# A change to a kernel

A Trainium2 kernel in raw Bass. Each change is traced through the code before it is run; then its result is given, and at the end why.

## The inputs

From the reference program:

~~~python
kernel_name = 'mk_adj_preln_d1_adj_256_1eaeac'
_drawn_inputs = setup_inputs
def setup_inputs(seed: int = 0):
    np.random.seed(seed)
    _w = jnp.asarray
    def _rec_inputs():
        import jax
        import jax.numpy as jnp
        _gk = jax.random.key(seed)
        x = -0.0005207 + 1.001 * jax.random.normal(jax.random.fold_in(_gk, 1), (8, 2048, 256), jnp.float32)
        _w = (1.0 + jnp.arange(2048, dtype=jnp.float32)) ** -0.5
        _w = _w / _w.mean()
        _pij = jnp.clip(0.00390625 * _w[:, None] * _w[None, :], 0.0, 1.0)
        _a = jax.random.uniform(jax.random.fold_in(_gk, 2), (8, 2048, 2048)) < _pij
        adj = _a.astype(jnp.int32)
        return x, adj
    x, adj = _rec_inputs()
    def _L0_gnn_setup():
        import jax, jax.numpy as jnp
        import numpy as np
        B, N, D = (8, 1024, 256)
        H, HO = (4, 64)
        T = 5
        NEG = -1000000000.0
        EPS = 1e-06
        key = jax.random.key(seed)
        ks = jax.random.split(key, 6)
        nodes_embed = jax.random.normal(ks[0], (B, N, D), dtype=jnp.float32)
        node_adj = jax.random.randint(ks[1], (B, N, N), 0, T + 1)
        W = jax.random.normal(ks[2], (H, D, HO), dtype=jnp.float32) * (1.0 / np.sqrt(D))
        a_src = jax.random.normal(ks[3], (H, T, HO), dtype=jnp.float32) * 0.1
        a_dst = jax.random.normal(ks[4], (H, T, HO), dtype=jnp.float32) * 0.1
        bias = jnp.zeros((H, HO), dtype=jnp.float32)
        ln_gamma = jnp.ones((H, HO), dtype=jnp.float32)
        ln_beta = jnp.zeros((H, HO), dtype=jnp.float32)
        return {'nodes_embed': nodes_embed, 'node_adj': node_adj, 'W': W, 'a_src': a_src, 'a_dst': a_dst, 'bias': bias, 'ln_gamma': ln_gamma, 'ln_beta': ln_beta}
    _L0_gnn_all = _L0_gnn_setup()
    _L0_gnn_in = {k: v for k, v in _L0_gnn_all.items() if k in ('W', 'a_src', 'a_dst', 'bias', 'ln_gamma', 'ln_beta', )}
    del _L0_gnn_all
    return {
        "x": x,
        "adj": adj,
        "L0_gnn_W": _L0_gnn_in["W"],
        "L0_gnn_a_src": _L0_gnn_in["a_src"],
        "L0_gnn_a_dst": _L0_gnn_in["a_dst"],
        "L0_gnn_bias": _L0_gnn_in["bias"],
        "L0_gnn_ln_gamma": _L0_gnn_in["ln_gamma"],
        "L0_gnn_ln_beta": _L0_gnn_in["ln_beta"],
    }
def setup_inputs(seed=0):
    import zlib
    import numpy as np
    out = dict(_drawn_inputs(seed))
    spreads = {'L0_gnn_bias': (0.0, 0.1), 'L0_gnn_ln_gamma': (1.0, 0.2), 'L0_gnn_ln_beta': (0.0, 0.1)}
    factors = {}
    for name, (base, spread) in spreads.items():
        noise = np.random.default_rng([zlib.crc32(name.encode()), seed]).standard_normal(out[name].shape)
        drawn = base * np.exp(spread * noise) if base else spread * noise
        out[name] = jnp.asarray(drawn.astype(out[name].dtype))
    for name, factor in factors.items():
        out[name] = (out[name] * factor).astype(out[name].dtype)
    return out
~~~

## The kernel

This version passes the check below. Parts that the changes do not touch are left out, as marked.

~~~python
from contextlib import ExitStack
import concourse.bass as bass
from concourse import mybir
P = 128
HEADS, HEAD_DIM, TYPES = 4, 64, 5
DIM = HEADS * HEAD_DIM
KC = DIM // P
AUG = HEAD_DIM + 1
PROJ = 2 * HEADS * TYPES
SRC, DST = 0, HEADS * TYPES
UNIT_TILES = 4
UNIT = UNIT_TILES * P
# ... lines 13 to 17 left out
def done(n):
    return n + START + 1
def freed(n, depth):
    return n + START + 1 - depth
def wait_apart(engine, semaphore, value, passed):
    engine.wait_ge(semaphore, value)
    engine.sem_inc(passed, 1)
def in_pairs(rows):
    return rows.rearrange("(g p e) c -> p g e c", p=P, e=2)
def tile_pairs(sbuf):
    return sbuf.rearrange("p (g e) c -> p g e c", e=2)
# ... lines 29 to 37 left out
def build(nc, x, adj, W, a_src, a_dst, bias, gamma, beta, out):
    batches, nodes, _ = x.shape
    tiles = nodes // P
    all_tiles = batches * tiles
    units = all_tiles // UNIT_TILES
    groups = tiles // 4
    x_rows = x.rearrange("b n d -> (b n) d")
    adj_rows = adj.rearrange("b n m -> (b n) m")
    out_rows = out.rearrange("b n d -> (b n) d")
    h_dram = nc.dram_tensor("h_rows", (batches * nodes, HEADS * AUG), F32).ap()
    uv_dram = nc.dram_tensor("uv_rows", (batches * HEADS * P, tiles * 4 * AUG), F16).ap()
# ... lines 49 to 54 stand in the diff
        def sb(stack, name, shape, dt):
            return stack.enter_context(nc.sbuf_tensor(name, shape, dt))
        def ps(stack, name, shape, dt):
            return stack.enter_context(nc.psum_tensor(name, shape, dt))
        def sem(stack, name):
            return stack.enter_context(nc.semaphore(name))
        eps_row = sb(keep, "eps_row", [1, P], BF16)
        ident32 = sb(keep, "ident32", [P, P], F32)
        bias_b = sb(keep, "bias_b", [P, DIM], F32)
        gamma_b = sb(keep, "gamma_b", [P, DIM], F32)
        beta_b = sb(keep, "beta_b", [P, DIM], F32)
        rho = sb(keep, "rho", [P, all_tiles, HEADS], F32)
        neg_d = sb(keep, "neg_d", [P, batches * HEADS * tiles], F32)
        eps = sb(keep, "eps", [P, 2], F32)
        extremes = sb(keep, "extremes", [P, 3, HEADS], F32)
        any_edge = sb(keep, "any_edge", [P, 2, UNIT // 2], I32)
        verdict = sb(keep, "verdict", [P, 1], I32)
# ... lines 72 to 78 stand in the diff
            stats = sb(early, "stats", [P, tiles, 6], F32)
            x_loaded = [sem(early, f"x_loaded{q}") for q in (0, 1)]
            setup_block(nc, sb, ps, sem, W, a_src, a_dst, bias, gamma, beta, wx, eps_row, ident32,
                        bias_b, gamma_b, beta_b, eps, extremes, any_edge, x_rows, xt, x_loaded,
# ... lines 83 to 92 stand in the diff
def setup_block(nc, sb, ps, sem, W, a_src, a_dst, bias, gamma, beta, wx, eps_row, ident32,
                bias_b, gamma_b, beta_b, eps, extremes, any_edge, x_rows, xt, x_loaded, stats):
    tiles = xt[0].shape[1]
    with ExitStack() as s:
# ... lines 97 to 104 left out
        with nc.Block() as block:
            @block.sync
            def _(sp):
                for h in range(HEADS):
                    sp.dma_start(wx[:, :, h * HEAD_DIM:(h + 1) * HEAD_DIM],
                                 W[h].rearrange("(k p) e -> p k e", p=P)).then_inc(loaded, 16)
                last_batch = x_rows[x_rows.shape[0] - tiles * P:, :]
                sp.dma_start(tile_pairs(xt[0][:]), in_pairs(last_batch)).then_inc(x_loaded[0], 16)
                sp.wait_ge(a_clear, 1)
                for first, a in ((SRC, a_src), (DST, a_dst)):
                    for h in range(HEADS):
                        row, col = (h % 2) * HEAD_DIM, first + h * TYPES
                        with nc.allow_non_contiguous_dma(reason="1280 numbers, once"):
                            sp.dma_start(a_t[row:row + HEAD_DIM, h // 2, col:col + TYPES],
                                         a[h].rearrange("t e -> e t")).then_inc(a_loaded, 16)
                for row, to in ((bias, bias_b), (gamma, gamma_b), (beta, beta_b)):
                    flat = row.rearrange("h e -> (h e)").rearrange("(o n) -> o n", o=1)
                    sp.dma_start(to[:, :], flat.to_broadcast([P, DIM])).then_inc(broadcast, 16)
                sp.wait_ge(broadcast, 48)
            @block.gpsimd
            def _(pool):
                nc.gpsimd.memset(a_t[:], 0.0).then_inc(a_clear, 1)
                nc.gpsimd.memset(eps[:, 0:1], LN_EPS)
                nc.gpsimd.memset(eps[:, 1:2], HEAD_EPS)
                nc.gpsimd.memset(extremes[:], 0.0)
                nc.gpsimd.memset(any_edge[:], 0)
# ... lines 131 to 154 left out
            def _(dve):
                dve.wait_ge(transposed, 1)
                nc.vector.tensor_copy(w_t[:], w_ps[:]).then_inc(w_ready, 1)
                dve.wait_ge(x_loaded[0], 16)
                for t in range(tiles):
                    nc.vector.bn_stats(stats[:, t, :], xt[0][:, t, :])
                dve.wait_ge(projected, 1)
# ... lines 162 to 174 stand in the diff
        score = [sb(s, f"score{q}", [P, tiles, PROJ], F32) for q in (0, 1)]
        scoreT = [sb(s, f"scoreT{q}", [PROJ, span], F32) for q in (0, 1)]
        mean_var = sb(s, "mean_var", [P, tiles, 2], F32)
# ... lines 178 to 180 left out
        normed = [sb(s, f"normed{i}", [P, DIM], F32) for i in range(4)]
# ... lines 182 to 189 left out
        batch_max = sb(s, "batch_max", [P, 3, HEADS], F32)
        pair_max = sb(s, "pair_max", [P, pairs, HEADS], F32)
        t_ps = [ps(s, f"t_ps{i}", [P, KC, 2 * P], F32) for i in (0, 1)]
# ... lines 193 to 199 stand in the diff
        t_copied, h_made, h_copied = sem(s, "t_copied"), sem(s, "h_made"), sem(s, "h_copied")
        e_copied, sT_made, sT_copied = sem(s, "e_copied"), sem(s, "sT_made"), sem(s, "sT_copied")
        pairs_added, sum_made, sum_copied = (sem(s, "pairs_added"), sem(s, "sum_made"),
# ... lines 203 to 208 left out
        sum_stored, passed = sem(s, "sum_stored"), sem(s, "passed")
# ... lines 210 to 231 left out
        with nc.Block() as block:
            @block.gpsimd
            def _(pool):
                for one in (stats_done, mv_done, dev_done, rstd_done, shift_done, normed_done,
# ... lines 236 to 238 left out
                    pool.sem_inc(one, START)
                for one in (*x_loaded, *rows_stored, *uv_stored, sum_stored, *at_loaded):
                    pool.sem_inc(one, 16 * START)
                nc.gpsimd.memset(hsum[:, 0, :], float(span))
                nc.gpsimd.memset(hsum[:, 1, :], 0.0)
                for q in (0, 1):
                    last = nc.gpsimd.memset(haug[q][:, :, :, HEAD_DIM:AUG], 1.0)
                last.then_inc(ones_made, 1)
# ... lines 247 to 251 left out
                def slots(b, q):
                    if not is_at(b, batches):
                        cast_unit(nc, pool, adj_rows, edge_dram, edge_cast, b, q)
                    for t in range(tiles):
                        at_lo = lagging(b, q, t, HI_LAG, tiles)
                        if at_lo:
# ... lines 258 to 263 stand in the diff
                def load(b, q):
                    rows = in_pairs(x_rows[bass.ds(at(b) * span, span), :])
                    sp.dma_start(tile_pairs(xt[q][:]), rows).then_inc(x_loaded[q], 16)
                def store_uv(b, g):
                    wait_apart(sp, lo_done, done(tiles * b + 4 * g + 3), passed)
                    cols = slice(16 * g * AUG, 16 * (g + 1) * AUG)
                    four = uv_dram[bass.ds(at(b) * (HEADS * P), HEADS * P), cols]
# ... lines 271 to 273 left out
                def store_rows(b, q):
                    rows = bass.ds(at(b) * span, span)
                    wait_apart(sp, h_copied, done(tiles * b + tiles - 1), passed)
                    sp.dma_start(in_pairs(h_dram[rows, :]),
                                 tile_pairs(haug[q][:].rearrange("p t h e -> p t (h e)"))
                                 ).then_inc(rows_stored[q], 16)
                    wait_apart(sp, e_copied, done(tiles * b + tiles - 1), passed)
                    sp.dma_start(in_pairs(score_dram[rows, :]), tile_pairs(score[q][:])
                                 ).then_inc(rows_stored[q], 16)
                    wait_apart(sp, sT_copied, done(groups * b + groups - 1), passed)
                    sp.dma_start(scoreT_dram[:, rows], scoreT[q][:]).then_inc(rows_stored[q], 16)
                def store_sum(b):
                    wait_apart(sp, sum_copied, done(b), passed)
                    sp.dma_start(hsum_dram[bass.ds(at(b), 1), :], hsum[:].rearrange("o l c -> o (l c)")
                                 ).then_inc(sum_stored, 16)
                def slots(b, q):
                    if not (is_at(b, batches - 1) or is_at(b, batches)):
                        wait_apart(sp, normed_done, done(tiles * b - 1), passed)
                        load(b + 1, 1 - q)
                    if is_at(b, batches):
                        for k in range(groups):
                            sp.wait_ge(edge_cast[k % 2], 16 * (k // 2 + 1))
                            turn_unit(sp, edge_dram, at_bytes, at_loaded, k, k)
                    if not is_at(b, 0):
                        store_uv(b - 1, 0)
                        store_rows(b - 1, 1 - q)
                        store_uv(b - 1, 1)
# ... lines 301 to 306 stand in the diff
                for g in range(groups):
                    sp.wait_ge(uv_stored[g], 16 * (START + batches))
                sp.wait_ge(sum_stored, 16 * (START + batches))
            @block.scalar
            def _(act):
                def take_deviation(b):
                    act.wait_ge(mv_done, done(b))
                    act.wait_ge(rstd_done, freed(b, 1))
                    nc.scalar.activation(deviation[:], mean_var[:, :, 1], ACT.Sqrt,
                                         bias=eps[:, 0:1]).then_inc(dev_done, 1)
                def norm(b, q, t):
# ... lines 318 to 320 left out
                    nc.scalar.activation(normed[t % 4][:], xt[q][:, t, :], ACT.Relu,
                                         scale=rstd[q][:, t:t + 1], bias=shift[q][:, t:t + 1]
                                         ).then_inc(normed_done, 1)
                def copy_h(b, q, t):
# ... lines 325 to 327 left out
                    nc.scalar.activation(
                        haug[q][:, t, :, 0:HEAD_DIM],
                        h_ps[t % 4][:, 0:DIM].rearrange("p (h e) -> p h e", h=HEADS),
# ... lines 331 to 338 left out
                def exponentials(b, q, t):
                    act.wait_ge(e_copied, done(tiles * b + t + 3))
                    act.wait_ge(whole_done, freed(tiles * b + t + 3, tiles))
                    for first, scale, to in (
                            (DST, 1.0, u_exp[:, t:t + 4, :]), (DST, 0.01, v_exp[:, t:t + 4, :]),
                            (SRC, 0.99, rho[:, bass.ds(at(b) * tiles + t, 4), :])):
# ... lines 345 to 422 left out
            def _(dve):
                def take_stats(b, q, t):
                    if t == 0:
                        dve.wait_ge(x_loaded[q], 16 * done(b // 2))
# ... lines 427 to 429 left out
                def take_mean_var(b, t):
                    wait_apart(dve, stats_done, done(groups * b + t // 4), passed)
# ... lines 432 to 435 left out
                def invert_deviation(b, q):
                    dve.wait_ge(dev_done, done(b))
                    dve.wait_ge(normed_done, freed(tiles * b, tiles + 1))
                    nc.vector.reciprocal(rstd[q][:], deviation[:]).then_inc(rstd_done, 1)
                def take_shift(b, q):
                    dve.wait_ge(rstd_done, done(b))
# ... lines 442 to 456 left out
                def add_pairs(b, q):
                    wait_apart(dve, t_copied, done(pairs * b + pairs - 1), passed)
# ... lines 459 to 466 left out
                def make_uv(b, q, t):
                    if is_at(b, 0) and t == 0:
                        dve.wait_ge(ones_made, 1)
# ... lines 470 to 488 left out
                def take_sum(b):
                    dve.wait_ge(sum_made, done(b))
                    dve.wait_ge(sum_stored, 16 * (b + START))
                    nc.vector.tensor_copy(heads_of(hsum[:, 0, :])[:, :, 0:HEAD_DIM],
                                          heads_of(sum_ps[0:1, 0:DIM])).then_inc(max_done, 1)
                def take_sum_lo(b):
                    dve.wait_ge(max_done, done(3 * b + 1))
                    nc.vector.tensor_tensor(heads_of(hsum[:, 1, :])[:, :, 0:HEAD_DIM],
                                            heads_of(sum_ps[0:1, 0:DIM]),
                                            heads_of(hsum[:, 0, :])[:, :, 0:HEAD_DIM],
                                            ALU.subtract).then_inc(sum_copied, 1)
                def take_batch_max(b, q):
                    dve.wait_ge(e_copied, done(tiles * b + tiles - 1))
                    dve.wait_ge(max_done, done(3 * b - 1))
                    wait_apart(dve, pair_max_done, done(pairs * b + pairs - 1), passed)
                    nc.vector.tensor_scalar(
                        neg_d[:, bass.ds(at(b) * (HEADS * tiles), HEADS * tiles)].rearrange(
# ... lines 506 to 556 left out
                dve.sem_inc(stats_done, groups)
                for g in range(groups):
                    take_mean_var(0, 4 * g)
# ... lines 560 to 565 stand in the diff
    rows = bass.ds(k * UNIT, UNIT)
    nc.gpsimd.dma_start(edge_dram[rows, :].bitcast(F8), adj_rows[rows, :]).then_inc(edge_cast[parity], 16)
def turn_unit(sp, edge_dram, at_bytes, at_loaded, k, slot):
    sp.dma_start_transpose(at_bytes[slot][:].bitcast(U16),
# ... lines 570 to 576 stand in the diff
    passes = heads * slots
    chunks, halves = tiles // 4, 2
    half_tiles = tiles // halves
# ... lines 580 to 585 stand in the diff
        other = [sb(s, f"other{i}", [P, tiles // 2, 2 * UNIT], U8) for i in (0, 1)]
        uv = [sb(s, f"uv{i}", [P, tiles, 2 * COLS], F16) for i in (0, 1)]
        lone = [sb(s, f"lone{i}", [1, 2, 2, AUG], F16) for i in (0, 1)]
        s_row = [sb(s, f"s_row{i}", [P, span], F32) for i in (0, 1)]
# ... lines 590 to 592 left out
        y = sb(s, "y", [P, tiles, DIM], F32)
# ... lines 594 to 597 left out
        o = sb(s, "o", [P, tiles, HEAD_DIM], F32)
        scaled = sb(s, "scaled", [P, tiles, HEAD_DIM], F32)
        stat = sb(s, "stat", [P, 4, tiles], F32)
        m_ps = [ps(s, f"m_ps{i}", [P, UNIT_TILES, 512], F32) for i in (0, 1)]
        uv_loaded = [sem(s, f"uv_loaded{i}") for i in (0, 1)]
        s_loaded = [sem(s, f"s_loaded{i}") for i in (0, 1)]
        h_loaded, x_loaded, y_stored = sem(s, "h_loaded"), sem(s, "x_in_loaded"), sem(s, "y_stored")
        passed, pe_passed = sem(s, "passed"), sem(s, "pe_passed")
# ... lines 606 to 610 left out
        v_copied = sem(s, "v_copied")
        rden_done, weighted, biased = sem(s, "rden_done"), sem(s, "weighted"), sem(s, "biased")
        h_used, summed, centred = sem(s, "h_used"), sem(s, "summed"), sem(s, "centred")
# ... lines 614 to 620 stand in the diff
            cols = row[:, h * HEAD_DIM:(h + 1) * HEAD_DIM]
            return cols.unsqueeze(1).to_broadcast([P, tiles, HEAD_DIM])
        def of_node(pairs_of_tiles, j):
            return pairs_of_tiles[:, j // 2, :].rearrange("p (i e) -> p i e", e=2)[:, :, j % 2]
        def tile_of(bytes_of_unit, j, it):
            rows = of_node(bytes_of_unit[:].bitcast(F8), j)[:, it // 2 * 2 * P:(it // 2 + 1) * 2 * P]
            return rows.rearrange("p (m o) -> p m o", o=2)[:, :, it % 2]
        def half_words(bytes_of_unit, m):
            return bytes_of_unit[:, m * half_tiles // 2:(m + 1) * half_tiles // 2, :].bitcast(I32)
        with nc.Block() as block:
            @block.gpsimd
# ... lines 632 to 648 stand in the diff
                    return in_pairs(dram[bass.ds(b * span, span), :])
                def load_scores(b, h, q):
                    row = SRC + h * TYPES
                    cols = bass.ds(b * span, span)
                    sp.dma_start(s_row[q][:], scoreT_dram[row:row + 1, cols].to_broadcast([P, span])
                                 ).then_inc(s_loaded[q], 16)
                def load_uv(b, h, q):
                    rows = uv_dram[bass.ds((HEADS * b + h) * P, P), :]
# ... lines 657 to 664 stand in the diff
                    wait_apart(sp, y_done, done(HEADS * b + HEADS - 1), passed)
                    sp.dma_start(batch_rows(out_rows, b), tile_pairs(y[:])).then_inc(y_stored, 16)
                def head_window(b, h, last):
                    n, q = HEADS * b + h, h % 2
                    if not (last and h == HEADS - 1):
                        wait_apart(sp, half_used, done(halves * slots * n - 1), passed)
                        load_uv(b + (h + 1) // HEADS, (h + 1) % HEADS, 1 - q)
                    if not (last and h >= HEADS - 2):
                        wait_apart(sp, bits_done, done(chunks * n + chunks - 1), passed)
                        load_scores(b + (h + 2) // HEADS, (h + 2) % HEADS, q)
# ... lines 675 to 680 stand in the diff
                        load_x(b)
                    if h == HEADS - 1 and not last:
                        for u in range(slots):
                            wait_apart(sp, others_done, done(halves * (slots * n + u) + halves - 1), passed)
                            wait_apart(sp, checked, done(slots * n + u), passed)
                            k = slots * (b + 1) + u
                            wait_apart(sp, edge_cast[u % 2], 16 * (k // 2 + 1), passed)
                            turn_unit(sp, edge_dram, at, at_loaded, k, u)
# ... lines 689 to 704 left out
                sp.wait_ge(y_stored, 16 * (START + batches))
            @block.scalar
            def _(act):
                def take_neg(b, h, n):
# ... lines 709 to 711 left out
                    nc.scalar.activation(neg_now[q][:], neg_d[:, bass.ds(first, tiles)], ACT.Copy
                                         ).then_inc(neg_ready, 1)
                def compare(n, q, j):
                    if j == 0:
                        act.wait_ge(s_loaded[q], 16 * done(n // 2))
# ... lines 717 to 719 left out
                    one = nc.scalar.activation(of_node(bits[q][:].bitcast(I8), j), s_row[q][:], ACT.Sign,
                                               scale=-1.0, bias=neg_now[q][:, j:j + 1])
                    if j % 4 == 3:
                        one.then_inc(bits_done, 1)
# ... lines 724 to 728 left out
                def square(n):
                    act.wait_ge(centred, done(n))
                    nc.scalar.activation(scaled[:], o[:], ACT.Square).then_inc(squared, 1)
                def head_deviation(n):
                    act.wait_ge(var_done, done(n))
                    nc.scalar.activation(stat[:, 2, :], stat[:, 1, :], ACT.Sqrt, bias=eps[:, 1:2],
                                         scale=1.0 / HEAD_DIM).then_inc(dev_done, 1)
# ... lines 736 to 772 left out
            def _(pe):
                def one_pass(p, n, q, u):
                    if u == 0:
                        wait_apart(pe, uv_loaded[q], 32 * (n // 2 + 1) + 16 * START, pe_passed)
# ... lines 777 to 797 left out
            def _(dve):
                def first_bits_by_dve():
                    dve.wait_ge(s_loaded[0], 16 * done(0))
# ... lines 801 to 826 left out
                def evacuate(p, b, u, h):
# ... lines 828 to 830 left out
                    for it in range(UNIT_TILES):
                        sums = m_ps[u % 2][:, it, :]
                        last = nc.vector.scalar_tensor_tensor(
                            out=parts[:, it, :, :].rearrange("p l e -> p (l e)"), in0=sums[:, 0:COLS],
                            scalar=rho_now[:, UNIT_TILES * u + it, h:h + 1], in1=v_part[u % 2][:, it, :],
                            op0=ALU.mult, op1=ALU.add)
                    last.then_inc(evacuated, 1)
                def fold(p, n, u):
# ... lines 839 to 841 left out
                    nc.vector.tensor_tensor(num[:, UNIT_TILES * u:UNIT_TILES * (u + 1), :], parts[:, :, 0, :],
                                            parts[:, :, 1, :], ALU.add).then_inc(folded, 1)
                def invert_sums(n):
                    dve.wait_ge(folded, done(slots * n + slots - 1))
                    nc.vector.reciprocal(rden[:], num[:, :, HEAD_DIM]).then_inc(rden_done, 1)
                def weigh(n):
                    dve.wait_ge(rden_done, done(n))
                    dve.wait_ge(scale_done, done(n - 1))
                    nc.vector.tensor_tensor(o[:], num[:, :, 0:HEAD_DIM], over(rden[:]), ALU.mult
                                            ).then_inc(weighted, 1)
                def add_bias(n, h):
                    dve.wait_ge(weighted, done(n))
                    nc.vector.tensor_tensor(o[:], o[:], row_of_head(bias_b, h), ALU.add).then_inc(biased, 1)
                def relu_add_h(n, b, h):
                    dve.wait_ge(biased, done(n))
                    if h == 0:
                        dve.wait_ge(h_loaded, 16 * done(b))
                    nc.vector.scalar_tensor_tensor(
                        out=o[:], in0=o[:], scalar=0.0, in1=h_own[:, :, h * AUG:h * AUG + HEAD_DIM],
                        op0=ALU.max, op1=ALU.add).then_inc(h_used, 1)
                def head_sum(n):
                    dve.wait_ge(h_used, done(n))
                    nc.vector.tensor_reduce(stat[:, 0, :], o[:], axis=AX.X, op=ALU.add).then_inc(summed, 1)
                def centre(n):
                    dve.wait_ge(summed, done(n))
                    nc.vector.scalar_tensor_tensor(out=o[:], in0=over(stat[:, 0, :]), scalar=1.0 / HEAD_DIM,
                                                   in1=o[:], op0=ALU.mult, op1=ALU.subtract
                                                   ).then_inc(centred, 1)
                def variance(n):
                    dve.wait_ge(squared, done(n))
                    nc.vector.tensor_reduce(stat[:, 1, :], scaled[:], axis=AX.X, op=ALU.add
                                            ).then_inc(var_done, 1)
                def invert_deviation(n):
                    dve.wait_ge(dev_done, done(n))
                    nc.vector.reciprocal(stat[:, 3, :], stat[:, 2, :]).then_inc(rstd_done, 1)
                def scale(n):
                    dve.wait_ge(rstd_done, done(n))
                    nc.vector.scalar_tensor_tensor(out=scaled[:], in0=o[:], scalar=-1.0,
                                                   in1=over(stat[:, 3, :]), op0=ALU.mult,
                                                   op1=ALU.mult).then_inc(scale_done, 1)
                def times_gamma(n, b, h):
                    dve.wait_ge(scale_done, done(n))
                    nc.vector.tensor_tensor(scaled[:], scaled[:], row_of_head(gamma_b, h), ALU.mult
                                            ).then_inc(gamma_done, 1)
                def add_to_y(n, b, h):
                    cols = y[:, :, h * HEAD_DIM:(h + 1) * HEAD_DIM]
# ... lines 888 to 899 stand in the diff
                    p, q = slots * n + u, h % 2
                    before = not (first and h == 0)
                    two_before = not (first and h <= 1)
# ... lines 903 to 908 left out
                    b2, h2 = b - (h <= 1), (h - 2) % HEADS
                    mask_half(p, n, q, u, 0)
                    if u == 1 and two_before:
                        times_gamma(n - 2, b2, h2)
# ... lines 913 to 920 stand in the diff
                    other_half(p, u, 1)
                    check_quarter(p, u, h)
                    if u == 0 and two_before:
                        invert_deviation(n - 2)
                        scale(n - 2)
                    if u == 1 and two_before:
                        add_to_y(n - 2, b2, h2)
# ... lines 928 to 953 left out
                evacuate(passes - 1, batches - 1, slots - 1, HEADS - 1)
                fold(passes - 1, n, slots - 1)
# ... lines 956 to 962 stand in the diff
                centre(n)
                variance(n)
                invert_deviation(n)
# ... lines 966 to 972 stand in the diff
        top_byte = sb(s, "top_byte", [P, 1], F32)
        most = sb(s, "most", [P, 3, HEADS], F32)
# ... lines 975 to 977 left out
        with nc.Block() as block:
            @block.vector
            def _(dve):
                nc.vector.tensor_reduce(byte[:], any_edge[:].bitcast(U8), axis=AX.XY, op=ALU.max
# ... lines 982 to 987 left out
                nc.vector.tensor_scalar(good[:, 4, :], top_byte[:].to_broadcast([P, HEADS]),
# ... lines 989 to 994 left out
            def _(pool):
                pool.wait_ge(summed, 1)
                nc.gpsimd.partition_all_reduce(most[:].rearrange("p a h -> p (a h)"),
                                               extremes[:].rearrange("p a h -> p (a h)"), P,
                                               bass.bass_isa.ReduceOp.max)
                nc.gpsimd.partition_all_reduce(top_byte[:], byte[:], P, bass.bass_isa.ReduceOp.max
                                               ).then_inc(reduced, 1)
def general_block(nc, sb, ps, sem, batches, tiles, all_tiles, x_rows, adj_rows, out_rows, h_dram,
                  score_dram, scoreT_dram, ident32, bias_b, gamma_b, beta_b, eps, verdict):
    span = tiles * P
    with ExitStack() as s:
        edge = sb(s, "g_edge", [P, span], I32)
        target = sb(s, "g_target", [P, TYPES, span], F32)
        match = sb(s, "g_match", [P, span], F32)
        weight = sb(s, "g_weight", [P, span], F32)
        probs_t = sb(s, "g_probs_t", [P, tiles, P], F32)
        h_head = sb(s, "g_h_head", [P, tiles, HEAD_DIM], F32)
        source = sb(s, "g_source", [P, PROJ], F32)
        h_own = sb(s, "g_h_own", [P, DIM], F32)
        x_own = sb(s, "g_x_own", [P, DIM], F32)
# ... lines 1015 to 1017 left out
        o = sb(s, "g_o", [P, DIM], F32)
        sq = sb(s, "g_sq", [P, DIM], F32)
# ... lines 1020 to 1024 left out
        turned, turned_copied, product_done = (sem(s, "g_turned"), sem(s, "g_turned_copied"),
                                               sem(s, "g_product_done"))
        head_done, var_done, dev_done = sem(s, "g_head_done"), sem(s, "g_var_done"), sem(s, "g_dev_done")
        y_done, y_stored, chain = sem(s, "g_y_done"), sem(s, "g_y_stored"), sem(s, "g_chain")
# ... lines 1029 to 1031 left out
        def over_head(t):
            return t.unsqueeze(2).to_broadcast([P, HEADS, HEAD_DIM])
        with nc.Block() as block:
            @block.sync
            def _(sp):
                wrong = sp.value_load(verdict[0:1, 0:1], min_val=0, max_val=1)
                with sp.If(wrong > 0):
                    for one in (head_done, product_done):
                        sp.sem_inc(one, 1)
                    sp.sem_inc(y_stored, 16)
                    with sp.Fori(0, all_tiles) as n:
                        rows = bass.ds(n * P, P)
                        b = n // tiles
                        sp.wait_ge(y_stored, 16 * n + 16)
                        for to, row in ((edge, adj_rows), (source, score_dram), (x_own, x_rows)):
                            sp.dma_start(to[:], row[rows, :]).then_inc(own_loaded, 16)
                        sp.dma_start(by_head(h_own), h_dram[rows, :].rearrange(
                            "p (h e) -> p h e", h=HEADS)[:, :, 0:HEAD_DIM]).then_inc(own_loaded, 16)
                        for h in range(HEADS):
                            sp.wait_ge(head_done, HEADS * n + h + 1)
                            first = DST + h * TYPES
                            sp.dma_start(target[:], scoreT_dram[first:first + TYPES,
                                                                bass.ds(b * span, span)]
                                         .rearrange("(o t) n -> o t n", o=1)
                                         .to_broadcast([P, TYPES, span])).then_inc(head_loaded, 16)
# ... lines 1057 to 1059 left out
                        sp.wait_ge(y_done, n + 1)
                        sp.dma_start(out_rows[rows, :], o[:]).then_inc(y_stored, 16)
                    sp.wait_ge(y_stored, 16 * all_tiles + 16)
                sp.nop()
            @block.scalar
            def _(act):
                wrong = act.value_load(verdict[0:1, 0:1], min_val=0, max_val=1)
                with act.If(wrong > 0):
                    with act.Fori(0, all_tiles) as n:
                        for h in range(HEADS):
# ... lines 1070 to 1072 left out
                            act.wait_ge(turned, HEADS * n + h + 1)
                            for quarter in range(tiles // 4):
                                cols = slice(4 * quarter, 4 * quarter + 4)
                                last = nc.scalar.activation(probs_t[:, cols, :], t_ps[:, cols, :], ACT.Copy)
                            last.then_inc(turned_copied, 1)
                        act.wait_ge(var_done, n + 1)
                        nc.scalar.activation(hstat[:, 2, :], hstat[:, 1, :], ACT.Sqrt, bias=eps[:, 1:2],
                                             scale=1.0 / HEAD_DIM).then_inc(dev_done, 1)
                act.nop()
            @block.tensor
            def _(pe):
                wrong = pe.value_load(verdict[0:1, 0:1], min_val=0, max_val=1)
                with pe.If(wrong > 0):
                    with pe.Fori(0, all_tiles) as n:
                        for h in range(HEADS):
# ... lines 1088 to 1091 left out
                            last.then_inc(turned, 1)
# ... lines 1093 to 1102 left out
            def _(dve):
# ... lines 1104 to 1106 left out
                with dve.If(wrong > 0):
                    with dve.Fori(0, all_tiles) as n:
# ... lines 1109 to 1149 left out
                        nc.vector.tensor_reduce(hstat[:, 1, :], by_head(sq), axis=AX.X, op=ALU.add
                                                ).then_inc(var_done, 1)
                        dve.wait_ge(dev_done, n + 1)
# ... lines 1153 to 1157 left out
                        nc.vector.tensor_tensor(o[:], o[:], x_own[:], ALU.add).then_inc(y_done, 1)
# ... lines 1159 to 1178 left out
~~~

## The check

Each version is built for the chip and then run in the instruction-level simulator with its race detector on. The run must end, and the outputs must be finite and agree with the reference within bounds. A version can fail by a data race, a semaphore race, a deadlock, NaN or inf, wrong values, a read of memory that it has not written, or a refusal by the build. The simulator fills memory that was never written with NaN and refuses most reads of bytes that still belong to an earlier tile.

## Change 1, to the kernel above

~~~diff
--- before.py
+++ after.py
@@ -49,6 +49,8 @@
     score_dram = nc.dram_tensor("score_rows", (batches * nodes, PROJ), F32).ap()
     scoreT_dram = nc.dram_tensor("score_cols", (PROJ, batches * nodes), F32).ap()
     edge_dram = nc.dram_tensor("edge_pairs", (batches * nodes, nodes // 2), U16).ap()
+    xb_dram = nc.dram_tensor("x_and_beta", (batches * nodes, DIM), F32).ap()
+    betas_dram = nc.dram_tensor("betas", (nodes, DIM), F32).ap()
     hsum_dram = nc.dram_tensor("h_sum", (batches, 2 * HEADS * AUG), F16).ap()
     keep = ExitStack()
     with keep:
@@ -72,7 +74,9 @@
         at = [sb(keep, f"at{u}", [P, tiles // 2, 2 * UNIT], U8) for u in range(groups)]
         at_loaded = [sem(keep, f"at_loaded{u}") for u in range(groups)]
         edge_cast = [sem(keep, f"edge_cast{i}") for i in (0, 1)]
+        beta_added = sem(keep, "beta_added")
         turned = (edge_dram, at, at_loaded, edge_cast)
+        shifted = (xb_dram, betas_dram, beta_added)
         with ExitStack() as early:
             wx = sb(early, "wx", [P, KC, DIM + PROJ], F32)
             xt = [sb(early, f"xt{q}", [P, tiles, DIM], F32) for q in (0, 1)]
@@ -83,10 +87,10 @@
                         stats)
             rows_block(nc, sb, ps, sem, batches, tiles, groups, x_rows, adj_rows, wx, ident32, rho,
                        neg_d, eps, extremes, h_dram, uv_dram, score_dram, scoreT_dram, hsum_dram,
-                       xt, stats, x_loaded, turned)
+                       xt, stats, x_loaded, turned, beta, shifted)
         edges_block(nc, sb, ps, sem, batches, tiles, units, x_rows, adj_rows, out_rows,
                     h_dram, uv_dram, scoreT_dram, hsum_dram, eps_row, bias_b, gamma_b, beta_b,
-                    rho, neg_d, eps, any_edge, turned)
+                    rho, neg_d, eps, any_edge, turned, shifted)
         verdict_block(nc, sb, ps, sem, extremes, any_edge, verdict)
         general_block(nc, sb, ps, sem, batches, tiles, all_tiles, x_rows, adj_rows, out_rows, h_dram,
                       score_dram, scoreT_dram, ident32, bias_b, gamma_b, beta_b, eps, verdict)
@@ -162,13 +166,14 @@
                 nc.vector.tensor_copy(wx[:, :, DIM:DIM + PROJ], v_ps[:, :, 0:PROJ])
 def rows_block(nc, sb, ps, sem, batches, tiles, groups, x_rows, adj_rows, wx, ident32, rho, neg_d,
                eps, extremes, h_dram, uv_dram, score_dram, scoreT_dram, hsum_dram, xt, stats, x_loaded,
-               turned):
+               turned, beta, shifted):
     pairs = tiles // 2
     steps = batches // 2
     span = tiles * P
     COPY_LAG, ACROSS_LAG, EXP_LAG, HI_LAG = 4, 7, 9, 13
     PRODUCT_LAG, SCORE_LAG, SUM_LAG, UV_LAG = 1, 2, 3, 5
     edge_dram, at_bytes, at_loaded, edge_cast = turned
+    xb_dram, betas_dram, beta_added = shifted
     WHOLES = 8
     with ExitStack() as s:
         haug = [sb(s, f"haug{q}", [P, tiles, HEADS, AUG], F32) for q in (0, 1)]
@@ -193,7 +198,7 @@
         h_ps = [ps(s, f"h_ps{i}", [P, 512], F32) for i in range(4)]
         sT_ps = ps(s, "sT_ps", [P, 4 * P], F32)
         sum_ps = ps(s, "sum_ps", [P, 512], F32)
-        ones_made = sem(s, "ones_made")
+        ones_made, first_rows = sem(s, "ones_made"), sem(s, "first_rows")
         stats_done, mv_done, dev_done = sem(s, "stats_done"), sem(s, "mv_done"), sem(s, "dev_done")
         rstd_done, shift_done = sem(s, "rstd_done"), sem(s, "shift_done")
         normed_done, transposed = sem(s, "normed_done"), sem(s, "transposed")
@@ -258,6 +263,9 @@
                             split_lo(*at_lo)
                 for b in range(batches):
                     slots(b, b % 2)
+                    if b == batches // 2:
+                        pool.wait_ge(first_rows, 32)
+                        add_betas(nc, xb_dram, betas_dram, beta_added, 0, span)
                 slots(batches, 0)
             @block.sync
             def _(sp):
@@ -301,6 +309,10 @@
                         store_sum(b - 1)
                         for g in range(2, groups):
                             store_uv(b - 1, g)
+                flat = beta.rearrange("h e -> (h e)").rearrange("(o n) -> o n", o=1)
+                sp.dma_start(betas_dram[:, :], flat.to_broadcast([span, DIM])).then_inc(first_rows, 16)
+                sp.dma_start(by_partition(xb_dram[0:span, :]), by_partition(x_rows[0:span, :])
+                             ).then_inc(first_rows, 16)
                 all_batches(sp, slots)
                 for q in (0, 1):
                     sp.wait_ge(rows_stored[q], 16 * (START + STORES * steps))
@@ -560,6 +572,11 @@
                 invert_deviation(0, 0)
                 take_shift(0, 0)
                 all_batches(dve, slots)
+def by_partition(rows):
+    return rows.rearrange("(p t) c -> p (t c)", p=P)
+def add_betas(nc, xb_dram, betas_dram, beta_added, b, span):
+    nc.gpsimd.dma_start(by_partition(xb_dram[b * span:(b + 1) * span, :]), by_partition(betas_dram),
+                        accum_op=ALU.add, max_dma_last_dim=8192).then_inc(beta_added, 16)
 def cast_unit(nc, pool, adj_rows, edge_dram, edge_cast, k, parity):
     if k >= 2:
         pool.wait_ge(edge_cast[parity], 16 * (k // 2))
@@ -570,7 +587,7 @@
                            edge_dram[bass.ds(k * UNIT, UNIT), :]).then_inc(at_loaded[slot], 16)
 def edges_block(nc, sb, ps, sem, batches, tiles, units, x_rows, adj_rows, out_rows,
                 h_dram, uv_dram, scoreT_dram, hsum_dram, eps_row, bias_b, gamma_b, beta_b,
-                rho, neg_d, eps, any_edge, turned):
+                rho, neg_d, eps, any_edge, turned, shifted):
     span = tiles * P
     slots = tiles // UNIT_TILES
     heads = batches * HEADS
@@ -580,6 +597,7 @@
     COLS = 2 * AUG
     CASTS_AHEAD = 8
     edge_dram, at, at_loaded, edge_cast = turned
+    xb_dram, betas_dram, beta_added = shifted
     with ExitStack() as s:
         bits = [sb(s, f"bits{i}", [P, tiles // 2, 2 * span], U8) for i in (0, 1)]
         mask = [sb(s, f"mask{i}", [P, tiles // 2, 2 * UNIT], U8) for i in (0, 1)]
@@ -614,7 +632,7 @@
         squared, var_done, dev_done = sem(s, "squared"), sem(s, "var_done"), sem(s, "dev_done")
         rstd_done, scale_done, gamma_done = (sem(s, "rstd_done"), sem(s, "scale_done"),
                                              sem(s, "gamma_done"))
-        y_added, y_done = sem(s, "y_added"), sem(s, "y_done")
+        y_done, x_copied = sem(s, "y_done"), sem(s, "x_copied")
         def over(t):
             return t.unsqueeze(2).to_broadcast([P, tiles, HEAD_DIM])
         def row_of_head(row, h):
@@ -632,17 +650,21 @@
             def _(pool):
                 for one in (neg_ready, rho_ready, bits_done, masks_done, others_done, half_used, checked,
                             v_copied, evacuated, folded, rden_done, weighted, biased, h_used, summed, centred,
-                            squared, var_done, dev_done, rstd_done, scale_done, gamma_done, y_added, y_done):
+                            squared, var_done, dev_done, rstd_done, scale_done, gamma_done, y_done):
                     pool.sem_inc(one, START)
-                for one in (*uv_loaded, *s_loaded, h_loaded, x_loaded, y_stored):
+                for one in (*uv_loaded, *s_loaded, h_loaded, x_loaded, y_stored, x_copied):
                     pool.sem_inc(one, 16 * START)
                 for i in (0, 1):
                     last = nc.gpsimd.memset(lone[i][:], 0.0)
                 last.then_inc(sums_clear, 1)
-                for n in range(units - CASTS_AHEAD):
+                for n in range(units - HEADS):
                     if n > 0:
                         pool.wait_ge(centred, done(n - 1))
-                    cast_unit(nc, pool, adj_rows, edge_dram, edge_cast, n + CASTS_AHEAD, n % 2)
+                    if n < units - CASTS_AHEAD:
+                        cast_unit(nc, pool, adj_rows, edge_dram, edge_cast, n + CASTS_AHEAD, n % 2)
+                    if n % HEADS == 1:
+                        pool.wait_ge(x_copied, 16 * done(n // HEADS))
+                        add_betas(nc, xb_dram, betas_dram, beta_added, n // HEADS + 1, span)
             @block.sync
             def _(sp):
                 def batch_rows(dram, b):
@@ -657,8 +679,13 @@
                     sp.dma_start(uv[q][:].rearrange("p t c -> p (t c)"), rows).then_inc(uv_loaded[q], 16)
                     sums = hsum_dram[bass.ds(b, 1), :].rearrange("o (l h e) -> o h l e", l=2, h=HEADS)
                     sp.dma_start(lone[q][:, 1, :, :], sums[:, h, :, :]).then_inc(uv_loaded[q], 16)
+                def copy_x(b):
+                    rows = bass.ds(b * span, span)
+                    sp.dma_start(by_partition(xb_dram[rows, :]), by_partition(x_rows[rows, :])
+                                 ).then_inc(x_copied, 16)
                 def load_x(b):
-                    sp.dma_start(tile_pairs(y[:]), batch_rows(x_rows, b)).then_inc(x_loaded, 16)
+                    wait_apart(sp, beta_added, 16 * (b + 1), passed)
+                    sp.dma_start(tile_pairs(y[:]), batch_rows(xb_dram, b)).then_inc(x_loaded, 16)
                 def load_h(b):
                     sp.dma_start(tile_pairs(h_own[:]), batch_rows(h_dram, b)).then_inc(h_loaded, 16)
                 def store_y(b):
@@ -675,6 +702,8 @@
                     if h == 0 and not is_first(b):
                         wait_apart(sp, h_used, done(n - 1), passed)
                         load_h(b)
+                    if h == 0 and not last:
+                        copy_x(b + 1)
                     if h == 1 and not is_first(b):
                         store_y(b - 1)
                         wait_apart(sp, y_stored, 16 * (b + START), passed)
@@ -888,12 +917,7 @@
                     if h == 0:
                         dve.wait_ge(x_loaded, 16 * done(b))
                     dve.wait_ge(gamma_done, done(n))
-                    nc.vector.tensor_tensor(cols, cols, scaled[:], ALU.add).then_inc(y_added, 1)
-                def add_beta(n, h):
-                    cols = y[:, :, h * HEAD_DIM:(h + 1) * HEAD_DIM]
-                    dve.wait_ge(y_added, done(n))
-                    nc.vector.tensor_tensor(cols, cols, row_of_head(beta_b, h), ALU.add
-                                            ).then_inc(y_done, 1)
+                    nc.vector.tensor_tensor(cols, cols, scaled[:], ALU.add).then_inc(y_done, 1)
                 def turn(b, h, u):
                     first = isinstance(b, int) and b == 0
                     n = HEADS * b + h
@@ -913,8 +937,6 @@
                     if u >= 2 or before:
                         evacuate(p - 2, bg, ug, hg)
                     mask_half(p, n, q, u, 1)
-                    if u == 2 and two_before:
-                        add_beta(n - 2, h2)
                     other_half(p, u, 0)
                     if u >= 2 or before:
                         fold(p - 2, n if u >= 2 else n - 1, ug)
@@ -956,7 +978,6 @@
                 invert_sums(n)
                 add_to_y(n - 1, batches - 1, HEADS - 2)
                 weigh(n)
-                add_beta(n - 1, HEADS - 2)
                 add_bias(n, HEADS - 1)
                 relu_add_h(n, batches - 1, HEADS - 1)
                 head_sum(n)
@@ -966,7 +987,6 @@
                 scale(n)
                 times_gamma(n, batches - 1, HEADS - 1)
                 add_to_y(n, batches - 1, HEADS - 1)
-                add_beta(n, HEADS - 1)
 def verdict_block(nc, sb, ps, sem, extremes, any_edge, verdict):
     with ExitStack() as s:
         byte = sb(s, "byte", [P, 1], F32)
~~~

### Trace

**1. Hunks in order.**
- Two DRAM tensors are added: `xb_dram` (16384 x 256 F32) and `betas_dram` (2048 x 256 F32).
- A semaphore `beta_added` is added and passed with both tensors as `shifted`.
- `rows_block` gains `beta`, `shifted` and `first_rows`. Its pool runs `add_betas(..., 0, span)` after batch 4, and its SP writes `betas_dram` and `xb_dram[0:span]`.
- `by_partition` and `add_betas` are new. The latter is an accumulating Pool DMA.
- `edges_block` drops `y_added`, adds `x_copied`, lengthens the pool loop and adds `copy_x`.
- `load_x` now reads `xb_dram`, after a wait on `beta_added`.
- `add_beta` goes, with all its calls. `add_to_y` now increments `y_done`.

**2. Shapes and operands.** From the inputs, batches = 8, nodes = 2048, tiles = 16, units = 32, span = 2048, slots = 4. `by_partition` turns [2048, 256] into [128, 4096], so destination and source of the accumulate agree. It is issued by `nc.gpsimd`, and the Trainium skill's DMA page gives accumulate to that path only. The argument 8192 equals 2048 fp32 elements in bytes; its exact meaning is not printed. The broadcast source `flat.to_broadcast([span, DIM])` repeats a source, not a destination. No SBUF is added.

**3. Who writes batch 0 of `xb_dram`, and is it complete before the accumulate?** SP issues the betas write and the copy of `x_rows[0:span, :]`, each adding 16 to `first_rows`. Pool does `pool.wait_ge(first_rows, 32)`. Since 32 is the total of both DMAs, nothing partial can meet it. Only then does `add_betas` for batch 0 run. That place is ordered.

**4. Does the removal of `add_beta` leave a stale wait?** `y_added` was incremented by `add_to_y` and waited on by `add_beta`; both uses go. `y_done` is now incremented by `add_to_y`, once per head as before. `store_y` waits for `done(HEADS * b + HEADS - 1)`: for batch 0 that is done(3), the fourth increment. Counts agree. Successive heads write disjoint columns of `y`, so nothing needs an intermediate wait. The sum is x + beta + scaled, the same value up to rounding.

**5. Pool loop counts.** `range(units - HEADS)` gives n = 0..27. Casts run for n < 24, units 8..31, as before. Adds run at n = 1, 5, ..., 25, for batches 1..7. `copy_x(b + 1)` runs at h = 0 of every batch but the last, so batches 1..7. At n = 1 the wait is 16 * (START + 1), and at n = 25 it is 16 * (START + 7); both equal the total of copies through that batch. With batch 0 from the earlier block, `beta_added` ends at 128, and `load_x(7)` waits for 128.

**6. Can it deadlock?** For n = 1 the pool needs centred(0) and copy 1, which SP issues in window (0, 0). SP needs `beta_added` 32 only in window (1, 1). For n = 25 it needs centred(24) and copy 7, issued in window (6, 0), head 24; `load_x(7)` is in head 29. The casts needed at (1, 3), units 8..11, are issued at n = 0..3, whose waits are met earlier. No cycle appears in the printed lines.

**7. Are the increments of `x_copied` ordered with its waits?** Copy 1 is issued in window (0, 0), copy 2 in window (1, 0), on the same SP queue and the same semaphore. The waiter is the pool at n = 1, for 16 * (START + 1). What makes copy 2 start after copy 1 has landed? In windows 0 to 4 SP waits on `half_used`, `bits_done`, `h_used`, `others_done`, `checked` and `edge_cast`, among those printed. The `edge_cast` waits at (0, 3) are for units 4..7, which are cast by the rows block (batches 0..7 give units 0..7), so they say nothing of this pool loop. The compute semaphores come from Act, PE and DVE work that never looks at `x_copied` or at `xb_dram` batch 1. The first SP wait that depends on copy 1 is `wait_apart(sp, beta_added, 16 * (b + 1), passed)` in `load_x(1)`, in window (1, 1), which is after `copy_x(2)` in window (1, 0).

So copies 1 and 2 may both be in flight while the pool still waits. The Trainium skill's DMA page says that completion is not FIFO per issuing engine, and that two DMAs in flight on one semaphore let early engine completions of the second fill the count of the first. The wait at n = 1 can then be met by increments of copy 2. Nothing printed closes this.

**8. Is that only an unlikely timing?** Copy 1 has about four heads of time, so values would likely be right in one run. The question for a race detector is whether an order exists, and none does. The contrast is `cast_unit`: before unit k it does `pool.wait_ge(edge_cast[parity], 16 * (k // 2))`, so its increments are serialised. `copy_x` has no such wait.

**9. Same question for `beta_added`.** Add 0 to add 1: add 1 needs copy 1, issued in window (0, 0). `load_x(0)` is presumably in the prologue, whose lines are left out. Add 1 to add 2: add 2 at n = 5 waits for centred(4) and for x_copied 16 * (START + 2). Copy 2 precedes SP's wait for 32 in window (1, 1). Does centred(4) imply that wait has passed? Head 4 needs h of batch 1, loaded in window (1, 0), and the loads for later heads in window (1, 1) are issued before `store_y`. `add_to_y` of head 4, which needs x of batch 1, follows its `centre`. So centred(4) does not depend on `load_x(1)`. The pool does not wait for add 1 before add 2 either. SP's wait for 32 can thus see increments of add 2 together with a partial add 1: a second unordered pair.

**10. Data consequence.** If the wait at n = 1 is passed early, `add_betas` would read and write batch 1 rows while copy 1 still writes them. That order rests on the ambiguous semaphore, so the semaphore fault is the primary one and the memory race derives from it.

**11. Weighing.** Shapes, totals, the first batch and progress hold. The two semaphores with several DMAs outstanding do not: `x_copied` between copies 1 and 2, and `beta_added` between adds 1 and 2. The `x_copied` pair is met first. The lack of order holds whatever the timing, so a semaphore race is the forecast; the remaining chance of a pass is that the detector regards one queue's DMAs as ordered.

Verdict before the run: it fails with a semaphore race (chance of passing: 23 in 100).

### Result

The version failed with a semaphore race.

~~~text
SemaphoreRace: Pool (I-4430) increments semaphore 106:beta_added from 112 to 128 and is not ordered after SP (I-4616)'s wait for it >= 112, which can be met by Pool (I-4420) (incremented it to 112) and also by this update: on hardware the wait may pass after either.
~~~

## Trying a fix

Step 9 finds it for adds 1 and 2: here add 7 takes `beta_added` from 112 to 128 around the wait of `load_x(6)` for 112, met by add 6. Each add must wait for its predecessor. Step 7's same slip in `copy_x` is mended too.

~~~diff
--- before.py
+++ after.py
@@ -665,4 +665,5 @@
                     if n % HEADS == 1:
                         pool.wait_ge(x_copied, 16 * done(n // HEADS))
+                        pool.wait_ge(beta_added, 16 * (n // HEADS + 1))
                         add_betas(nc, xb_dram, betas_dram, beta_added, n // HEADS + 1, span)
             @block.sync
@@ -704,4 +705,5 @@
                         load_h(b)
                     if h == 0 and not last:
+                        wait_apart(sp, x_copied, 16 * (b + START), passed)
                         copy_x(b + 1)
                     if h == 1 and not is_first(b):
~~~

Add b now starts after the 16 * b increments of the earlier adds, so it follows everything a wait for that count counted. Copy b + 1 likewise follows 16 * (START + b). At b = 0 the initial increment alone meets that wait, and later waits need only older DMAs, so no cycle appears. The remaining risk is a hidden fault, such as the reuse of `scaled` now that no DVE wait follows `add_to_y`; a pass is likely. Chance of passing: 85 in 100.

The patched version passed the check.

The run confirms that waiting for the previous add cures the `beta_added` fault; the patched version was not run on a chip. "Each add must wait for its predecessor" is too strong: an add that follows SP's wait is safe as well. "no DVE wait follows `add_to_y`" is false: many follow, none printed for `y_done`. The `x_copied` wait, never tested alone, may be needless.

## Why change 1 failed

The deciding rule is the Trainium skill's, on its DMA page: two DMAs in flight on one semaphore can fill each other's count. Before the change, `load_x` read `x_rows`, which nothing writes. Likely, the cast waits order the earlier adds, since a semaphore write lands only after every earlier write of its engine; the cast waits after add 6 count only casts issued before it. A chip could therefore load batch 6 rows still lacking beta (not run).

The trace in hindsight. The outcome was right, but the pair ranked first was not the one reported. Step 9 decided it: it named `beta_added` and asked whether the next add follows SP's wait.

Its "The pool does not wait for add 1 before add 2 either" is false by the DMA page's rule on semaphore writes: `cast_unit` at n = 4 waits for 96, unit 10, cast at n = 2, after add 1. Step 9's conclusion about a partial add 1 and step 11's "`beta_added` between adds 1 and 2" fall with it, and so does the try's "Step 9 finds it for adds 1 and 2". The last cast, at n = 23, waits for unit 29, cast at n = 21 before add 6, so the uncovered pair is adds 6 and 7.

Step 7's "Nothing printed closes this" and its naming of the wait in `load_x(1)` as the first SP wait that depends on copy 1, step 8's "none does" and step 11's "The `x_copied` pair is met first" are likely false: uv loads issued after copy 1 are consumed before SP's `half_used` wait in window (0, 3), though the increment of `half_used` is left out. What steps 7, 10 and 11 conclude about copies 1 and 2 likely falls with them. The patched version lacks that doubt: `copy_x(2)` waits for copy 1.

To carry over. When several DMAs share one counting semaphore and a wait counts one of them without the next, check for each such pair, the last above all, that the next increment follows the consumer's wait or the earlier completion. Order borrowed from other DMAs ends where those DMAs end.
